# A change to a kernel

A Trainium2 kernel in raw Bass. Each change is traced through the code before it is run; then its result is given, and at the end why.

## The inputs

From the reference program:

~~~python
kernel_name = 'mk_seq_postln_d1_jaxref_r8_f053d9'
~~~

The reference program's inputs, by name, type and shape:

~~~text
L0_attn_q: float32 [4, 512, 128]
L0_attn_Wq: float32 [128, 128]
L0_attn_Wk: float32 [128, 128]
L0_attn_Wv: float32 [128, 128]
L0_attn_Wo: float32 [128, 128]
L0_attn_bo: float32 [128]
L0_ffn_Wqkv: float32 [6, 128, 3072]
L0_ffn_q_scale: float32 [6, 64]
L0_ffn_k_scale: float32 [6, 64]
L0_ffn_Wo: float32 [6, 1024, 128]
L0_ffn_ln_g: float32 [6, 128]
L0_ffn_ln_b: float32 [6, 128]
L0_ffn_W1: float32 [6, 128, 682]
L0_ffn_b1: float32 [6, 682]
L0_ffn_W2: float32 [6, 341, 128]
L0_ffn_b2: float32 [6, 128]
~~~

## The kernel

This version passes the check below. Parts that the changes do not touch are left out, as marked.

~~~python
from contextlib import ExitStack
import numpy as np
import concourse.bass as bass
from concourse import mybir
F32 = mybir.dt.float32
BF16 = mybir.dt.bfloat16
F16 = mybir.dt.float16
U16 = mybir.dt.uint16
ALU = mybir.AluOpType
ACT = mybir.ActivationFunctionType
AX = mybir.AxisListType
P = 128
B, L, C = 4, 512, 128
TPB = L // P
TPL = B * TPB
LN_EPS = 1e-5
XW = L + 8
# ... lines 18 to 23 left out
HEADS, DH = 16, 64
INNER = HEADS * DH
PAIRS = HEADS // 2
WIN = 32
WPT = P // WIN
FF = int(C * 4 * 2 / 3)
FCH = -(-FF // P)
BIAS = 2 * FF + FCH * P
FFN_COLS = BIAS + 2 * FCH + 3
STAGED = 3
GH = 4
# ... lines 35 to 42 stand in the diff
    with ExitStack() as ctx:
        def sb(name, shape, dt=F32):
            return ctx.enter_context(nc.sbuf_tensor(name, shape, dt))
        def sem(name):
            return ctx.enter_context(nc.semaphore(name))
        w_sb = sb("a_w", [P, 3 * C])
        wo_sb = sb("a_wo", [P, C])
        bo_sb = sb("a_bo", [P, C])
        relu_sb = sb("a_relu", [P, 2, P], F16)
        slope_sb = sb("a_slope", [P, AH, 2, P], F16)
        qT = sb("a_qT", [AROWS, AH, L], BF16)
# ... lines 54 to 66 left out
        prob = sb("a_prob", [P, 2, 4, L])
        oT = sb("a_oT", [P, L])
        rden = sb("a_rden", [P, TPB, 4])
# ... lines 70 to 72 left out
        stats = sb("a_stats", [P, TPB, 6])
        mv = sb("a_mv", [P, TPB, 2])
        rstd = sb("a_rstd", [P, TPB])
        x1 = sb("a_x1", [P, TPB, P])
# ... lines 77 to 80 left out
        loaded, boot, k_zero, step_ok = sem("a_loaded"), sem("a_boot"), sem("a_k_zero"), sem("a_step_ok")
        xT_mm, xT_ok, qkv_mm, qkv_ok, v_ok, split_ok, cut_ok, chain = map(
            sem, ["a_xT_mm", "a_xT_ok", "a_qkv_mm", "a_qkv_ok", "a_v_ok", "a_split_ok", "a_cut_ok", "a_chain"])
        turnq_mm, turnk_mm, qT_ok, kT_ok, p1_mm, max_ok, m_ok, m_mm, mT_ok, mrow_ok = map(
            sem, ["a_turnq_mm", "a_turnk_mm", "a_qT_ok", "a_kT_ok", "a_p1_mm", "a_max_ok", "a_m_ok", "a_m_mm",
                  "a_mT_ok", "a_mrow_ok"])
        sT_mm, exp_ok, o_mm, oT_ok, back_mm, rden_ok, o_ok, oc_mm, oc_ok, y_mm = map(
            sem, ["a_sT_mm", "a_exp_ok", "a_o_mm", "a_oT_ok", "a_back_mm", "a_rden_ok", "a_o_ok", "a_oc_mm", "a_oc_ok",
                  "a_y_mm"])
        sum_ok, res_ok, bn_ok, mv_ok, eps_ok, rstd_ok, x1_ok, x1T_mm, xw_ok = map(
            sem, ["a_sum_ok", "a_res_ok", "a_bn_ok", "a_mv_ok", "a_eps_ok", "a_rstd_ok", "a_x1_ok", "a_x1T_mm",
# ... lines 92 to 155 left out
            def scores(b, g, j, half):
                if j == 0 and half == 0:
                    pe.wait_ge(mrow_ok, (b * 4 + g + 1) * 48)
                u = 8 * g + 2 * j + half
                upto(pe, exp_ok, b, 32, u - 1)
                for n in range(2):
                    h = 4 * g + 2 * half + n
                    out = sT_bank[:, 2 * half + n, :]
                    pe.matmul(out, kT[:, h, j * P:(j + 1) * P], qT[:, h, :], start=True, stop=True)
                    for piece in range(SLOPE_PARTS[h]):
                        last = pe.matmul(out[:, j * P:(j + 1) * P], relu_sb[:, 1, :], slope_sb[:, h, piece, :],
                                         start=False, stop=True, skip_group_check=True)
                last.then_inc(sT_mm, 1)
# ... lines 169 to 186 left out
            def project(b):
                if b:
                    pe.wait_ge(xT_ok, b)
                for t in range(TPB):
                    last = pe.matmul(misc[:, t, :], x1_tok[:, b * TPB + t, :], ident[:], start=True, stop=True,
                                     is_transpose=True)
                last.then_inc(xT_mm, 1)
                pe.wait_ge(xT_ok, b + 1)
                if b:
                    pe.wait_ge(qkv_ok, 2 * b)
                for t in range(TPB):
                    last = pe.matmul(sT_bank[:, t, 0:3 * C], xT[:, b % 2, t, :], w_sb[:], start=True, stop=True)
                last.then_inc(qkv_mm, 1)
# ... lines 200 to 218 left out
            def project_out(b):
                upto(pe, oc_ok, b, 1, 1)
                for t in range(TPB):
                    last = pe.matmul(misc[:, t, :], ocT[:, t, :], wo_sb[:], start=True, stop=True)
                last.then_inc(y_mm, 1)
# ... lines 224 to 286 left out
            def copy(out, in_):
                return act.activation(out, in_, ACT.Copy)
# ... lines 289 to 495 left out
    to = wv_in[:, k].rearrange("p (q a d) -> p a q d", a=2, d=DH)[:, a]
    at = 2 * INNER + a * (INNER // 2)
    return to, wqkv[layer][:, at:at + INNER // 2].rearrange("p (q d) -> p q d", d=DH)
def fold_values(nc, wqkv, wo, wv_in, wo_in, loaded, wvo, ident):
    with ExitStack() as ctx:
# ... lines 501 to 503 left out
        turn_mm, wvT_ok, fold_mm, even_ok, odd_ok = (
            ctx.enter_context(nc.semaphore(n)) for n in ("v_turn_mm", "wvT_ok", "fold_mm", "wvo_even_ok", "wvo_odd_ok"))
# ... lines 506 to 516 left out
            def turn(l):
                pe.wait_ge(loaded[l % STAGED], 48 * (l // STAGED + 1))
                if l:
                    pe.wait_ge(wvT_ok, l)
                for p in range(PAIRS):
                    last = pe.matmul(turned[:, p, :], wv_in[:, l % STAGED, p * P:(p + 1) * P], ident[:], start=True, stop=True, is_transpose=True)
                last.then_inc(turn_mm, 1)
# ... lines 524 to 553 left out
def projection_block(wqk, wqkv, layer, part, half):
    to = wqk[:, layer % 2, part, half, :].rearrange("p (h d) -> p h d", d=DH // 2)
    columns = wqkv[layer][:, part * INNER:(part + 1) * INNER].rearrange("p (h g d) -> p g h d", g=2, d=DH // 2)
    return to, columns[:, half]
def local_layers(nc, args, state, held):
    (wqkv, ffn, qk_scales, rot_base, masks) = args
    x_shift, ident, halfneg, eps = state
    (wqk_sb, wvo, ffn_sb), (qk_loaded, ffn_loaded) = held
    with ExitStack() as ctx:
        def sb(name, shape, dt=F32):
            return ctx.enter_context(nc.sbuf_tensor(name, shape, dt))
        def ps(name, shape):
            return ctx.enter_context(nc.psum_tensor(name, shape, F32))
        def sem(name):
            return ctx.enter_context(nc.semaphore(name))
        w1_sb, w2_sb = ffn_sb[:, 0:2 * FF], ffn_sb[:, 2 * FF:2 * FF + FCH * P]
        b_lin, b_gate = (ffn_sb[:, BIAS + FCH * k:BIAS + FCH * (k + 1)] for k in range(2))
        b2_sb, ln_g, ln_b = (ffn_sb[:, BIAS + 2 * FCH + k:BIAS + 2 * FCH + k + 1] for k in range(3))
        scale_sb = sb("scale_sb", [P, 4, DEPTH])
        rot_sb = sb("rot_sb", [P, 4, L])
        mask_sb = sb("mask_sb", [P, 8, 2 * WIN])
        tiny = sb("tiny", [P, 1])
        same_head = sb("same_head", [P, P])
        pick_head = sb("pick_head", [P, GH])
        sq = sb("sq", [P, 2, L])
        sumk = sb("sumk", [P, L])
        sumq = sb("sumq", [P, L])
        rk = sb("rk", [P, L])
        rq = sb("rq", [P, 2, TPB * GH])
        rq8 = sb("rq8", [P, 2, TPB * GH])
        pk = sb("pk", [P, 4, L])
# ... lines 585 to 600 stand in the diff
        mv = sb("mv", [P, TPB, 2])
        rstd = sb("rstd", [P, TPB])
        xn = sb("xn", [P, TPB, P])
        xnT = sb("xnT", [P, L])
        hid = sb("hid", [P, FCH, L])
        bank_a = ps("bank_a", [P, 2, L])
        bank_z = ps("bank_z", [P, WPT, L])
        bank_y = ps("bank_y", [P, L])
        bank_f = ps("bank_f", [P, L])
# ... lines 610 to 623 stand in the diff
        kpad_in, qpair_in, prev_in = sem("kpad_in"), sem("qpair_in"), sem("prev_in")
        def after(eng, s, n, each=1):
            if n >= 0:
                eng.wait_ge(s, (n + 1) * each)
        def quarter(n):
            return 0 <= n < QUARTERS
        def unit_at(s, stage):
            u, left = divmod(s - LAG_FF - stage, GROUPS)
            return u if left == 0 and 0 <= u < UNITS else None
        def rows_at(s):
            u, left = divmod(s - 1, GROUPS)
            return u if left == 0 and 0 <= u < UNITS else None
        def layer_of(u):
            return u // B
        def cols(u, lo=0, hi=P, shift=0):
            at = (u % B) * XW + shift
            return x_shift[lo:hi, at:at + L]
        def tile_cols(u, t):
            at = (u % B) * XW + t * P
            return x_shift[:, at:at + P]
        block = ctx.enter_context(nc.Block())
        @block.sync
        def _(sp):
            for hh in range(GH):
                for part in range(2):
                    for half in range(2):
                        at = 2 * part * DH + half * (DH // 2)
                        sp.dma_start(scale_sb[32 * hh:32 * hh + 32, 2 * part + half, :],
                                     qk_scales.rearrange("a (l n) -> (a n) l", l=DEPTH)[at:at + DH // 2], allow_slow_non_contiguous=True
                                     ).then_inc(const_in, 16)
            sp.dma_start(rot_sb[:], rot_base).then_inc(const_in, 16)
            sp.dma_start(mask_sb[:], masks).then_inc(const_in, 16)
            def load_projection(layer):
                for part in range(2):
                    for half in range(2):
                        sp.dma_start(*projection_block(wqk_sb, wqkv, layer, part, half)).then_inc(qk_loaded, 16)
            def step(s):
# ... lines 661 to 679 stand in the diff
                    after(sp, xk_ok, u)
                    after(sp, z_mm, 4 * (u - 2) + 3)
                    sp.dma_start(xk_prev[WIN:P, u % 2], xk_own[0:P - WIN, u % 2]).then_inc(prev_in, 16)
                    sp.dma_start(xk_prev[0:WIN, u % 2, 1:TPB], xk_own[P - WIN:P, u % 2, 0:TPB - 1]).then_inc(prev_in, 16)
                layer, left = divmod(s, 16)
# ... lines 685 to 691 stand in the diff
            sp.wait_ge(prev_zero, 1)
            sp.wait_ge(kpad_zero, 1)
            for s in range(STEPS_ALL):
                step(s)
        @block.tensor
        def _(pe):
            def project(n, part, mm):
                u, g = divmod(n, GROUPS)
                for half in range(2):
                    last = pe.matmul(bank_a[:, half, :],
                                     wqk_sb[:, layer_of(u) % 2, part, half, g * P:(g + 1) * P], cols(u),
                                     start=True, stop=True)
                last.then_inc(mm, 1)
            def weigh_rows(n):
                u = n // GROUPS
                for t in range(TPB):
                    for c, rows in enumerate((xk_prev, xk_own)):
                        for w in range(WPT):
                            at = slice(WIN * w, WIN * w + WIN)
                            last = pe.matmul(bank_z[:, w, t * P:(t + 1) * P], rows[at, u % 2, t, :],
# ... lines 712 to 726 stand in the diff
                        for w in range(WPT):
# ... lines 728 to 735 stand in the diff
                n = min(P, FF - j * P)
                return pe.matmul(out[0:n, :], w1_sb[:, half * FF + j * P:half * FF + j * P + n], xnT[:],
                                 start=True, stop=True)
            def turn(out, tiles, mm):
                for t in range(TPB):
                    last = pe.matmul(out[:, t * P:(t + 1) * P], tiles(t), ident[:], start=True, stop=True,
# ... lines 742 to 749 stand in the diff
                    after(pe, sqq_ok, n - 1)
# ... lines 751 to 840 stand in the diff
        @block.scalar
# ... lines 842 to 909 stand in the diff
                step(s)
# ... lines 911 to 923 stand in the diff
                    after(pool, sumk_mm, n - 1)
                    pool.tensor_tensor(sumk[:], sq[:, 0, :], sq[:, 1, :], ALU.add).then_inc(sumk_ok, 1)
# ... lines 926 to 940 stand in the diff
                    pool.tensor_tensor(qfin[:, 1, :], pq[:, 2, :], pq[:, 3, :], ALU.add).then_inc(qfin_ok, 1)
            pool.memset(tiny[:], 1e-37)
            pool.memset(same_head[:], 0.0)
            pool.memset(pick_head[:], 0.0)
            pool.memset(xk_prev[:].rearrange("p a t c -> p (a t c)"), 0.0).then_inc(prev_zero, 1)
            pool.wait_ge(prev_zero, 1)
            for hh in range(GH):
                pool.memset(same_head[32 * hh:32 * hh + 32, 32 * hh:32 * hh + 32], 1.0)
                last = pool.memset(pick_head[32 * hh:32 * hh + 32, hh:hh + 1], 1.0)
            last.then_inc(const_ok, 1)
            for s in range(STEPS_ALL):
# ... lines 952 to 1043 stand in the diff
def last_norm(nc, out, x_shift, x1_tok, ident, halfneg, eps):
    out_v = out.rearrange("b (t p) c -> b p t c", p=P)
    with ExitStack() as ctx:
        def sb(name, shape, dt=F32):
            return ctx.enter_context(nc.sbuf_tensor(name, shape, dt))
        def sem(name):
            return ctx.enter_context(nc.semaphore(name))
        feat = sb("feat", [P, TPB, P])
        total = sb("total", [P, TPB, P])
        stats = sb("f_stats", [P, TPB, 6])
        mv = sb("f_mv", [P, TPB, 2])
        rstd = sb("f_rstd", [P, TPB])
        y = sb("f_y", [P, B, TPB, P])
        turned = ctx.enter_context(nc.psum_tensor("f_turned", [P, TPB, P], F32))
        feat_ok, turn_mm, sum_ok, bn_ok, mv_ok, eps_ok, rstd_ok, y_ok, stored = map(
            sem, ["feat_ok", "turn_mm", "sum_ok", "f_bn_ok", "f_mv_ok", "f_eps_ok", "f_rstd_ok", "f_y_ok", "stored"])
        block = ctx.enter_context(nc.Block())
        @block.scalar
        def _(act):
            for b in range(B):
# ... lines 1064 to 1069 left out
        def _(pe):
            for b in range(B):
# ... lines 1072 to 1079 left out
        def _(dve):
            for b in range(B):
# ... lines 1082 to 1084 left out
                dve.tensor_tensor(total[:], turned[:], x1_tok[:, b * TPB:(b + 1) * TPB, :], ALU.add).then_inc(sum_ok, 1)
# ... lines 1086 to 1092 left out
                last.then_inc(mv_ok, 1)
                dve.wait_ge(rstd_ok, b + 1)
# ... lines 1095 to 1099 left out
        def _(pool):
            for b in range(B):
                pool.wait_ge(mv_ok, b + 1)
                if b:
                    pool.wait_ge(y_ok, b)
                pool.tensor_tensor(rstd[:], mv[:, :, 1], eps[:], ALU.add).then_inc(eps_ok, 1)
                pool.wait_ge(eps_ok, b + 1)
# ... lines 1107 to 1116 left out
    half = np.arange(0, DH, 2, dtype=np.float32)
# ... lines 1118 to 1122 left out
    scale = np.power(base[None, :], power[:, None]).astype(np.float32)
    cos, sin = np.cos(freqs), np.sin(freqs)
# ... lines 1125 to 1130 left out
    ok = (j >= i) & (j <= i + WIN)
    first = ok & ~((np.arange(P)[:, None] < WIN) & (j < WIN))
# ... lines 1133 to 1137 left out
        part = (a.astype(np.float32).view(np.uint32) & np.uint32(0xFFFF0000)).view(np.float32)
# ... lines 1139 to 1152 left out
        back = np.where(tile > i, -1.0, 1.0)
        for part in three_parts(slope * inside):
# ... lines 1155 to 1158 left out
        for part in three_parts(np.broadcast_to(slope, (AH, L))):
# ... lines 1160 to 1172 left out
        def sb(name, shape, dt=F32):
            return ctx.enter_context(nc.sbuf_tensor(name, shape, dt))
# ... lines 1175 to 1183 left out
        qk_loaded, ffn_loaded = (ctx.enter_context(nc.semaphore(n)) for n in ("qk_loaded", "ffn_loaded"))
# ... lines 1185 to 1189 left out
        for part in range(2):
# ... lines 1191 to 1240 left out
~~~

## The check

Each version is built for the chip and then run in the instruction-level simulator with its race detector on. The run must end, and the outputs must be finite and agree with the reference within bounds. A version can fail by a data race, a semaphore race, a deadlock, NaN or inf, wrong values, a read of memory that it has not written, or a refusal by the build. The simulator fills memory that was never written with NaN and refuses most reads of bytes that still belong to an earlier tile. The race detector takes semaphore waits and drains, with what follows from them, as order. Queue order serves between TensorE's matmuls and transposes, except in the row-tile case below; on another engine it does not order a compute instruction's write after an earlier compute instruction's read, whatever the distance. It also counts as data races, when nothing orders them, two engines on one PSUM bank and 32-partition quadrant, reads included; two matmuls from different row tiles of one tiling mode into one bank and quadrant; and two Pool instructions in which different Q7 cores both read or both write the same 16 partitions, the cores being counted from each operand's start partition. A wait on an engine's compute instruction covers its earlier compute instructions. Most reads of SBUF or PSUM bytes last written under another tensor's name are refused, padding included.

## Change 1, to the kernel above

~~~diff
--- before.py
+++ after.py
@@ -35,8 +35,8 @@
 GROUPS = HEADS // GH
 UNITS = DEPTH * B
 QUARTERS = UNITS * GROUPS
-LAG_FF = 6
-STEPS_ALL = QUARTERS + 7
+LAG_FF = 7
+STEPS_ALL = QUARTERS + 9
 def alibi_attention(nc, args, state, first_weights):
     x, eye, wqkvT, woT, bo, q_const, k_const, relu_const, slope_const = args
     x_shift, x1_tok, ident, identb, halfneg, eps = state
@@ -585,16 +585,16 @@
         pq = sb("pq", [P, 4, L])
         kfin = sb("kfin", [P, 2, L])
         qfin = sb("qfin", [P, 2, L])
-        qpair = sb("qpair", [P, 2, 2, L])
-        kpad = sb("kpad", [P, 2, 2, 2, WIN + L])
-        s_in = sb("s_in", [P, TPB * GH, 2 * WIN])
+        qpair = sb("qpair", [P, 2, L])
+        kpad = sb("kpad", [P, 2, 2, WIN + L])
+        s_in = sb("s_in", [P, 2, TPB * GH, 2 * WIN])
         s_max = sb("s_max", [P, TPB * GH])
         lower = sb("lower", [P, 2, TPB * GH])
         prob = sb("prob", [P, 2, TPB * GH, 2 * WIN])
-        den = sb("den", [P, 2, TPB * GH])
+        den = sb("den", [P, TPB * GH])
         rden = sb("rden", [P, TPB * GH])
         pT = sb("pT", [P, 2, 2, TPB * GH, WIN])
-        zT = sb("zT", [P, WPT, TPB, GH, WIN])
+        zT = sb("zT", [P, 2, WPT, TPB, GH, WIN])
         xk_own = sb("xk_own", [P, 2, TPB, P])
         xk_prev = sb("xk_prev", [P, 2, TPB, P])
         stats = sb("stats", [P, TPB, 6])
@@ -610,14 +610,14 @@
         const_in, const_ok, prev_zero, kpad_zero = map(sem, ["const_in", "const_ok", "prev_zero", "kpad_zero"])
         k_mm, q_mm, sumk_mm, sumq_mm, s_mm, z_mm, y_mm = map(
             sem, ["k_mm", "q_mm", "sumk_mm", "sumq_mm", "s_mm", "z_mm", "y_mm"])
-        xk_mm, xt_mm, xnT_mm, gate1_mm, gate_mm, lin_mm, ff_mm = map(
-            sem, ["xk_mm", "xt_mm", "xnT_mm", "gate1_mm", "gate_mm", "lin_mm", "ff_mm"])
+        xk_mm, xt_mm, xnT_mm, gate_mm, lin_mm, ff_mm = map(
+            sem, ["xk_mm", "xt_mm", "xnT_mm", "gate_mm", "lin_mm", "ff_mm"])
         sqk_ok, sqq_ok, lnk_ok, rk_ok, lnq_ok, rq_ok, exp_ok, z01_ok, z23_ok, xk_ok, xnT_ok, gelu_ok = map(
             sem, ["sqk_ok", "sqq_ok", "lnk_ok", "rk_ok", "lnq_ok", "rq_ok", "exp_ok", "z01_ok", "z23_ok", "xk_ok",
                   "xnT_ok", "gelu_ok"])
         sqk0_ok, sqq0_ok, pk2_ok, pq2_ok = map(sem, ["sqk0_ok", "sqq0_ok", "pk2_ok", "pq2_ok"])
-        pk_ok, pq_ok, rden_ok, pT_ok, mask_ok, max_ok, rq8_ok, lower_ok = map(
-            sem, ["pk_ok", "pq_ok", "rden_ok", "pT_ok", "mask_ok", "max_ok", "rq8_ok", "lower_ok"])
+        pk_ok, pq_ok, floor_ok, den_ok, rden_ok, pT_ok, mask_ok, max_ok, rq8_ok, lower_ok = map(
+            sem, ["pk_ok", "pq_ok", "floor_ok", "den_ok", "rden_ok", "pT_ok", "mask_ok", "max_ok", "rq8_ok", "lower_ok"])
         xa_ok, xf_ok, bn_ok, mv_ok, xn_ok, hid_ok = map(sem, ["xa_ok", "xf_ok", "bn_ok", "mv_ok", "xn_ok", "hid_ok"])
         sumk_ok, sumq_ok, rotk_ok, kfin_ok, qfin_ok, pn_ok, eps_ok, rstd_ok = map(
             sem, ["sumk_ok", "sumq_ok", "rotk_ok", "kfin_ok", "qfin_ok", "pn_ok", "eps_ok", "rstd_ok"])
@@ -661,19 +661,19 @@
                 n = s
                 if quarter(n):
                     after(sp, kfin_ok, n)
-                    after(sp, s_mm, n - 2)
+                    after(sp, s_mm, n - 1)
                     for hh in range(GH):
                         p, e = hh // 2, hh % 2
                         for half in range(2):
                             to = 64 * e + 32 * half
-                            sp.dma_start(kpad[to:to + 32, n % 2, p, e, WIN:WIN + L],
+                            sp.dma_start(kpad[to:to + 32, p, e, WIN:WIN + L],
                                          kfin[32 * hh:32 * hh + 32, half, :]).then_inc(kpad_in, 16)
                     after(sp, qfin_ok, n)
                     for hh in range(GH):
                         p, e = hh // 2, hh % 2
                         for half in range(2):
                             to = 64 * e + 32 * half
-                            sp.dma_start(qpair[to:to + 32, n % 2, p, :],
+                            sp.dma_start(qpair[to:to + 32, p, :],
                                          qfin[32 * hh:32 * hh + 32, half, :]).then_inc(qpair_in, 16)
                 u = rows_at(s)
                 if u is not None:
@@ -685,7 +685,7 @@
                 if left == 2 and layer + 1 < DEPTH:
                     after(sp, q_mm, 16 * layer - 1)
                     load_projection(layer + 1)
-                layer, left = divmod(s - 22, 16)
+                layer, left = divmod(s - 4 * B - LAG_FF - 2, 16)
                 if left == 0 and 0 <= layer < DEPTH - 1:
                     after(sp, xf_ok, B * layer + B - 1)
                     sp.dma_start(ffn_sb[:], ffn[layer + 1]).then_inc(ffn_loaded, 16)
@@ -712,15 +712,15 @@
                                              pT[at, n % 2, c, t * GH:(t + 1) * GH, :].rearrange("p h q -> p (h q)"),
                                              start=(c == 0), stop=(c == 1), skip_group_check=True)
                 last.then_inc(z_mm, 1)
-            def project_out(n, heads):
+            def project_out(n):
                 u, g = divmod(n, GROUPS)
-                for hh in heads:
+                for hh in range(GH):
                     last = pe.matmul(bank_y[:].rearrange("p (t w q) -> p t w q", w=WPT, q=WIN),
                                      wvo[:, layer_of(u), GH * g + hh, :],
-                                     zT[:, :, :, hh, :].rearrange("p w t q -> p t w q"),
+                                     zT[:, n % 2, :, :, hh, :].rearrange("p w t q -> p t w q"),
                                      start=(g == 0 and hh == 0), stop=(g == GROUPS - 1 and hh == GH - 1),
                                      skip_group_check=True)
-                return last
+                last.then_inc(y_mm, 1)
             def scores(n):
                 for t in range(TPB):
                     for p in range(2):
@@ -728,8 +728,8 @@
                             at = t * P + w * WIN
                             c = (t % 2) * 2 * P + p * P
                             last = pe.matmul(bank_z[WIN * w:WIN * w + WIN, t // 2, c:c + P],
-                                             qpair[:, n % 2, p, at:at + WIN],
-                                             kpad[:, n % 2, p, :, at:at + 2 * WIN], start=True, stop=True,
+                                             qpair[:, p, at:at + WIN],
+                                             kpad[:, p, :, at:at + 2 * WIN], start=True, stop=True,
                                              skip_group_check=True)
                 last.then_inc(s_mm, 1)
             def first_half(out, u, half, j):
@@ -742,8 +742,8 @@
                                      is_transpose=True)
                 last.then_inc(mm, 1)
             def step(s):
-                n, c, e = s, s - 1, s - 3
-                u_sum, u_norm, u_gate, u_out = (unit_at(s, k) for k in range(4))
+                n, c, e, h = s, s - 1, s - 3, s - 4
+                u_sum, u_back, u_gate, u_lin, u_out = (unit_at(s, k) for k in (1, 2, 3, 4, 5))
                 u_rows = rows_at(s)
                 if quarter(n):
                     after(pe, qk_loaded, layer_of(n // GROUPS), 64)
@@ -751,90 +751,77 @@
                     after(pe, pq_ok, n - 1)
                     after(pe, xf_ok, n // GROUPS - B)
                     project(n, 1, k_mm)
-                if quarter(e):
-                    after(pe, pT_ok, e)
-                    after(pe, mask_ok, min(e + 1, QUARTERS - 1))
-                    u = e // GROUPS
-                    after(pe, xk_ok, u)
-                    after(pe, prev_in, u, 32)
-                    v = unit_at(s - 1, 1)
+                if quarter(c):
+                    after(pe, sumq_ok, c)
+                    after(pe, floor_ok, c)
+                    v = unit_at(s - 1, 3)
                     if v is not None:
-                        after(pe, xnT_ok, v)
-                    v = unit_at(s - 1, 2)
+                        after(pe, gelu_ok, v)
+                    v = unit_at(s - 1, 4)
                     if v is not None:
                         after(pe, hid_ok, v)
-                    v = unit_at(s - 1, 3)
-                    if v is not None:
-                        after(pe, xf_ok, v)
-                    v = rows_at(s - 1)
-                    if v is not None:
-                        after(pe, xk_ok, v)
-                    weigh_rows(e)
+                    for t in range(TPB):
+                        last = pe.matmul(bank_f[:, t * GH:(t + 1) * GH], sumq[:, t * P:(t + 1) * P], pick_head[:],
+                                         start=True, stop=True, skip_group_check=True)
+                    last.then_inc(sumq_mm, 1)
+                    after(pe, kpad_in, c, 128)
+                    after(pe, qpair_in, c, 128)
+                    after(pe, z01_ok, c - 3)
+                    scores(c)
                 if quarter(n):
                     after(pe, sqk_ok, n)
                     after(pe, pk_ok, n)
                     project(n, 0, q_mm)
-                if quarter(e):
-                    after(pe, z01_ok, e)
-                    after(pe, z23_ok, e)
-                    if e % GROUPS == 0:
-                        after(pe, xa_ok, e // GROUPS - 1)
-                    project_out(e, (0, 1))
-                if quarter(n):
                     after(pe, sumk_ok, n)
                     after(pe, lnq_ok, n - 1)
-                    v = unit_at(s, 1)
+                    pe.matmul(bank_f[:], same_head[:], sumk[:], start=True, stop=True).then_inc(sumk_mm, 1)
+                for stage, back, ok in ((2, 0, xn_ok), (2, 1, xnT_ok), (3, 1, gelu_ok), (4, 1, hid_ok), (5, 1, xf_ok)):
+                    v = unit_at(s - back, stage)
                     if v is not None:
-                        after(pe, xn_ok, v)
-                    v = unit_at(s - 1, 2)
-                    if v is not None:
-                        after(pe, hid_ok, v)
-                    pe.matmul(bank_f[:], same_head[:], sumk[:], start=True, stop=True).then_inc(sumk_mm, 1)
+                        after(pe, ok, v)
                 if quarter(e):
-                    project_out(e, (2, 3)).then_inc(y_mm, 1)
-                if u_norm is not None:
-                    after(pe, xn_ok, u_norm)
+                    after(pe, pT_ok, e)
+                    after(pe, mask_ok, min(c, QUARTERS - 1))
+                    after(pe, xk_ok, e // GROUPS)
+                    after(pe, prev_in, e // GROUPS, 32)
+                    weigh_rows(e)
+                if quarter(h):
+                    after(pe, z01_ok, h)
+                    after(pe, z23_ok, h)
+                    if h % GROUPS == 0:
+                        after(pe, xa_ok, h // GROUPS - 1)
+                    project_out(h)
+                if quarter(e):
+                    after(pe, z23_ok, e)
+                if u_sum is not None:
+                    after(pe, xa_ok, u_sum)
+                    turn(bank_z[:, 2, :], lambda t: tile_cols(u_sum, t), xt_mm)
+                if u_rows is not None:
+                    turn(bank_z[:, 2, :], lambda t: tile_cols(u_rows, t), xk_mm)
+                if u_back is not None:
+                    after(pe, xn_ok, u_back)
                     turn(bank_z[:, 3, :], lambda t: xn[:, t, :], xnT_mm)
-                if u_rows is not None:
-                    turn(bank_z[:, 3, :], lambda t: tile_cols(u_rows, t), xk_mm)
+                if u_gate is not None:
+                    after(pe, ffn_loaded, layer_of(u_gate), 16)
+                    after(pe, xnT_ok, u_gate)
+                    after(pe, floor_ok, min(n, QUARTERS - 1))
+                    for j in range(FCH):
+                        last = first_half((bank_z[:, 2, :], bank_z[:, 3, :], bank_f)[j], u_gate, 1, j)
+                    last.then_inc(gate_mm, 1)
+                if u_lin is not None:
+                    after(pe, gelu_ok, u_lin)
+                    after(pe, floor_ok, min(n, QUARTERS - 1))
+                    after(pe, lnq_ok, min(c, QUARTERS - 1))
+                    for j in range(FCH):
+                        last = first_half((bank_z[:, 2, :], bank_z[:, 3, :], bank_f)[j], u_lin, 0, j)
+                    last.then_inc(lin_mm, 1)
                 if u_out is not None:
                     after(pe, hid_ok, u_out)
                     for j in range(FCH):
                         m = min(P, FF - j * P)
-                        last = pe.matmul(bank_z[:, 2, :], w2_sb[0:m, j * P:(j + 1) * P], hid[0:m, j, :],
+                        last = pe.matmul(bank_z[:, 3, :], w2_sb[0:m, j * P:(j + 1) * P], hid[0:m, j, :],
                                          start=(j == 0), stop=(j == FCH - 1))
                     last.then_inc(ff_mm, 1)
-                if u_gate is not None:
-                    after(pe, ffn_loaded, layer_of(u_gate), 16)
-                    after(pe, xnT_ok, u_gate)
-                    first_half(bank_z[:, 2, :], u_gate, 1, 0)
-                    first_half(bank_z[:, 3, :], u_gate, 1, 1).then_inc(gate1_mm, 1)
-                    after(pe, lnk_ok, min(n, QUARTERS - 1))
-                    first_half(bank_f, u_gate, 1, 2).then_inc(gate_mm, 1)
-                if quarter(c):
-                    after(pe, kpad_in, c, 128)
-                    after(pe, qpair_in, c, 128)
-                    after(pe, z01_ok, c - 2)
-                    scores(c)
-                if quarter(n):
-                    after(pe, sumq_ok, n)
-                    after(pe, lnk_ok, n)
-                    if u_gate is not None:
-                        after(pe, gelu_ok, u_gate)
-                    for t in range(TPB):
-                        last = pe.matmul(bank_f[:, t * GH:(t + 1) * GH], sumq[:, t * P:(t + 1) * P], pick_head[:],
-                                         start=True, stop=True, skip_group_check=True)
-                    last.then_inc(sumq_mm, 1)
-                if u_sum is not None:
-                    after(pe, xa_ok, u_sum)
-                    after(pe, lnq_ok, min(n, QUARTERS - 1))
-                    turn(bank_f, lambda t: tile_cols(u_sum, t), xt_mm)
-                if u_gate is not None:
-                    after(pe, gelu_ok, u_gate)
-                    after(pe, lnq_ok, min(n, QUARTERS - 1))
-                    for j in range(FCH):
-                        last = first_half((bank_z[:, 2, :], bank_z[:, 3, :], bank_f)[j], u_gate, 0, j)
-                    last.then_inc(lin_mm, 1)
             pe.wait_ge(const_ok, 1)
             for s in range(STEPS_ALL):
                 step(s)
@@ -842,68 +829,69 @@
         def _(act):
             def copy(out, in_):
                 return act.activation(out, in_, ACT.Copy)
+            def exponentials(n, lo, hi):
+                for i in range(lo, hi):
+                    last = act.activation(prob[:, n % 2, i, :], s_in[:, n % 2, i, :], ACT.Exp,
+                                          bias=lower[:, n % 2, i:i + 1], scale=rq8[:, n % 2, i:i + 1])
+                return last
             def step(s):
-                n, c, e = s, s - 1, s - 3
-                u_norm, u_gate = unit_at(s, 1), unit_at(s, 2)
+                n, c, d, e = s, s - 1, s - 2, s - 3
+                u_back, u_gelu = unit_at(s, 2), unit_at(s, 4)
                 u_rows = rows_at(s)
+                if u_gelu is not None:
+                    act.preload_act_table(ACT.Gelu)
+                    after(act, gate_mm, u_gelu)
+                    after(act, ff_mm, u_gelu - 1)
+                    for j, bank in ((2, bank_f), (0, bank_z[:, 2, :]), (1, bank_z[:, 3, :])):
+                        m = min(P, FF - j * P)
+                        last = act.activation(hid[0:m, j, :], bank[0:m, :], ACT.Gelu, bias=b_gate[0:m, j:j + 1])
+                    last.then_inc(gelu_ok, 1)
+                    act.preload_act_table_set("natural_log_exp_and_others")
+                if quarter(d):
+                    after(act, lower_ok, d)
+                    after(act, pT_ok, d - 2)
+                    after(act, den_ok, d - 2)
+                    exponentials(d, 0, 5)
                 if quarter(n):
                     after(act, k_mm, n)
                     after(act, sumq_ok, n - 1)
                     act.activation(sq[:, 0, :], bank_a[:, 0, :], ACT.Square).then_inc(sqk0_ok, 1)
+                if quarter(c):
+                    after(act, sumq_mm, c)
+                    after(act, rq8_ok, c - 2)
+                    act.activation(rq[:, c % 2], bank_f[:, 0:TPB * GH], ACT.Ln, bias=tiny[:]).then_inc(lnq_ok, 1)
+                    after(act, lnq_ok, c)
+                    act.activation(rq[:, c % 2], rq[:, c % 2], ACT.Exp, scale=-0.5).then_inc(rq_ok, 1)
+                if quarter(n):
                     after(act, pk2_ok, n)
                     act.activation(sq[:, 1, :], bank_a[:, 1, :], ACT.Square).then_inc(sqk_ok, 1)
-                if quarter(e):
-                    after(act, z_mm, e)
-                    after(act, y_mm, e - 1)
-                    z = zT[:].rearrange("p w t h q -> p w (t h q)")
-                    copy(z[:, 0:2, :], bank_z[:, 0:2, :]).then_inc(z01_ok, 1)
-                    copy(z[:, 2:4, :], bank_z[:, 2:4, :]).then_inc(z23_ok, 1)
+                if quarter(d):
+                    exponentials(d, 5, TPB * GH).then_inc(exp_ok, 1)
                 if quarter(n):
                     after(act, q_mm, n)
                     after(act, sumk_ok, n)
                     act.activation(sq[:, 0, :], bank_a[:, 0, :], ACT.Square).then_inc(sqq0_ok, 1)
                     after(act, pq2_ok, n)
                     act.activation(sq[:, 1, :], bank_a[:, 1, :], ACT.Square).then_inc(sqq_ok, 1)
-                    after(act, sumk_mm, n)
-                    after(act, kfin_ok, n - 1)
-                    act.activation(rk[:], bank_f[:], ACT.Ln, bias=tiny[:]).then_inc(lnk_ok, 1)
+                    after(act, floor_ok, n)
+                    act.activation(rk[:], rk[:], ACT.Ln).then_inc(lnk_ok, 1)
                     after(act, lnk_ok, n)
                     act.activation(rk[:], rk[:], ACT.Exp, scale=-0.5).then_inc(rk_ok, 1)
-                if u_norm is not None:
-                    after(act, ffn_loaded, layer_of(u_norm), 16)
-                    after(act, xnT_mm, u_norm)
-                    after(act, lin_mm, u_norm - 1)
-                    act.activation(xnT[:], bank_z[:, 3, :], ACT.Identity, bias=ln_b, scale=ln_g).then_inc(xnT_ok, 1)
+                if quarter(e):
+                    after(act, z_mm, e)
+                    after(act, y_mm, e - 2)
+                    z = zT[:, e % 2].rearrange("p w t h q -> p w (t h q)")
+                    copy(z[:, 0:2, :], bank_z[:, 0:2, :]).then_inc(z01_ok, 1)
+                    copy(z[:, 2:4, :], bank_z[:, 2:4, :]).then_inc(z23_ok, 1)
                 if u_rows is not None:
                     after(act, xk_mm, u_rows)
                     after(act, z_mm, 4 * (u_rows - 2) + 3)
-                    copy(xk_own[:, u_rows % 2].rearrange("p t c -> p (t c)"), bank_z[:, 3, :]).then_inc(xk_ok, 1)
-                if u_gate is not None:
-                    act.preload_act_table(ACT.Gelu)
-                    after(act, gate1_mm, u_gate)
-                    after(act, ff_mm, u_gate - 1)
-                    for j, bank in enumerate((bank_z[:, 2, :], bank_z[:, 3, :], bank_f)):
-                        m = min(P, FF - j * P)
-                        if j == 2:
-                            after(act, gate_mm, u_gate)
-                        last = act.activation(hid[0:m, j, :], bank[0:m, :], ACT.Gelu, bias=b_gate[0:m, j:j + 1])
-                    last.then_inc(gelu_ok, 1)
-                    act.preload_act_table_set("natural_log_exp_and_others")
-                if quarter(n):
-                    after(act, sumq_mm, n)
-                    after(act, rq8_ok, n - 2)
-                    act.activation(rq[:, n % 2], bank_f[:, 0:TPB * GH], ACT.Ln, bias=tiny[:]).then_inc(lnq_ok, 1)
-                    after(act, lnq_ok, n)
-                    act.activation(rq[:, n % 2], rq[:, n % 2], ACT.Exp, scale=-0.5).then_inc(rq_ok, 1)
-                if quarter(c):
-                    after(act, lower_ok, c)
-                    after(act, pT_ok, c - 2)
-                    after(act, rden_ok, c - 2)
-                    for i in range(TPB * GH):
-                        last = act.activation(prob[:, c % 2, i, :], s_in[:, i, :], ACT.Exp,
-                                              bias=lower[:, c % 2, i:i + 1], scale=rq8[:, c % 2, i:i + 1],
-                                              accum_out=den[:, c % 2, i:i + 1])
-                    last.then_inc(exp_ok, 1)
+                    copy(xk_own[:, u_rows % 2].rearrange("p t c -> p (t c)"), bank_z[:, 2, :]).then_inc(xk_ok, 1)
+                if u_back is not None:
+                    after(act, ffn_loaded, layer_of(u_back), 16)
+                    after(act, xnT_mm, u_back)
+                    after(act, lin_mm, u_back - 1)
+                    act.activation(xnT[:], bank_z[:, 3, :], ACT.Identity, bias=ln_b, scale=ln_g).then_inc(xnT_ok, 1)
             act.preload_act_table_set("natural_log_exp_and_others")
             act.wait_ge(const_ok, 1)
             for s in range(STEPS_ALL):
@@ -911,13 +899,18 @@
         @block.gpsimd
         def _(pool):
             def step(s):
-                n, d = s, s - 2
-                u_norm = unit_at(s, 1)
-                if u_norm is not None:
-                    after(pool, mv_ok, u_norm)
-                    after(pool, xn_ok, u_norm - 1)
+                n, e = s, s - 3
+                u_back = unit_at(s, 2)
+                if quarter(e):
+                    after(pool, rden_ok, e)
+                    pool.tensor_tensor(prob[:, e % 2], prob[:, e % 2],
+                                       rden[:].unsqueeze(2).broadcast_to([P, TPB * GH, 2 * WIN]),
+                                       ALU.mult).then_inc(pn_ok, 1)
+                if u_back is not None:
+                    after(pool, mv_ok, u_back)
+                    after(pool, xn_ok, u_back - 1)
                     pool.tensor_tensor(rstd[:], mv[:, :, 1], eps[:, 0:TPB], ALU.add).then_inc(eps_ok, 1)
-                    after(pool, eps_ok, u_norm)
+                    after(pool, eps_ok, u_back)
                     pool.tensor_tensor(rstd[:], rstd[:], halfneg[:, 0:TPB], ALU.pow).then_inc(rstd_ok, 1)
                 if quarter(n):
                     after(pool, sqk_ok, n)
@@ -926,15 +919,14 @@
                     after(pool, pk_ok, n)
                     pool.tensor_tensor(pk[:, 0, :], pk[:, 0, :], pk[:, 1, :], ALU.subtract)
                     pool.tensor_tensor(pk[:, 2, :], pk[:, 2, :], pk[:, 3, :], ALU.add).then_inc(rotk_ok, 1)
-                if quarter(d):
-                    after(pool, rden_ok, d)
-                    pool.tensor_tensor(prob[:, d % 2], prob[:, d % 2],
-                                       rden[:].unsqueeze(2).broadcast_to([P, TPB * GH, 2 * WIN]),
-                                       ALU.mult).then_inc(pn_ok, 1)
-                if quarter(n):
                     after(pool, sqq_ok, n)
                     after(pool, sumq_mm, n - 1)
                     pool.tensor_tensor(sumq[:], sq[:, 0, :], sq[:, 1, :], ALU.add).then_inc(sumq_ok, 1)
+                    after(pool, rk_ok, n)
+                    after(pool, rotk_ok, n)
+                    after(pool, kpad_in, n - 1, 128)
+                    pool.tensor_tensor(kfin[:, 0, :], rk[:], pk[:, 0, :], ALU.mult)
+                    pool.tensor_tensor(kfin[:, 1, :], rk[:], pk[:, 2, :], ALU.mult).then_inc(kfin_ok, 1)
                     after(pool, pq_ok, n)
                     after(pool, qpair_in, n - 1, 128)
                     pool.tensor_tensor(qfin[:, 0, :], pq[:, 0, :], pq[:, 1, :], ALU.subtract)
@@ -952,92 +944,99 @@
                 step(s)
         @block.vector
         def _(dve):
-            def products(n, part, out, mm, first_square, second_ok, ok):
-                after(dve, mm, n)
+            def factors(n, part):
                 layer = layer_of(n // GROUPS)
                 first, second = (scale_sb[:, 2 * part + half, layer:layer + 1] for half in range(2))
-                cos, sin = rot_sb[:, 2 * part, :], rot_sb[:, 2 * part + 1, :]
-                x1, x2 = bank_a[:, 0, :], bank_a[:, 1, :]
-                dve.scalar_tensor_tensor(out[:, 1, :], x2, second, sin, ALU.mult, ALU.mult)
-                dve.scalar_tensor_tensor(out[:, 2, :], x2, second, cos, ALU.mult, ALU.mult).then_inc(second_ok, 1)
-                after(dve, first_square, n)
-                dve.scalar_tensor_tensor(out[:, 0, :], x1, first, cos, ALU.mult, ALU.mult)
-                dve.scalar_tensor_tensor(out[:, 3, :], x1, first, sin, ALU.mult, ALU.mult).then_inc(ok, 1)
+                return first, second, rot_sb[:, 2 * part, :], rot_sb[:, 2 * part + 1, :]
+            def second_products(n, part, out):
+                first, second, cos, sin = factors(n, part)
+                dve.scalar_tensor_tensor(out[:, 1, :], bank_a[:, 1, :], second, sin, ALU.mult, ALU.mult)
+                return dve.scalar_tensor_tensor(out[:, 2, :], bank_a[:, 1, :], second, cos, ALU.mult, ALU.mult)
+            def first_products(n, part, out):
+                first, second, cos, sin = factors(n, part)
+                dve.scalar_tensor_tensor(out[:, 0, :], bank_a[:, 0, :], first, cos, ALU.mult, ALU.mult)
+                return dve.scalar_tensor_tensor(out[:, 3, :], bank_a[:, 0, :], first, sin, ALU.mult, ALU.mult)
             def step(s):
-                n, c, d = s, s - 1, s - 2
-                u_sum, u_norm, u_gate, u_out = (unit_at(s, k) for k in range(4))
+                n, c, d, e = s, s - 1, s - 2, s - 3
+                u_add, u_sum, u_back, u_lin, u_out = (unit_at(s, k) for k in (0, 1, 2, 4, 5))
                 if quarter(n):
+                    after(dve, k_mm, n)
                     after(dve, kfin_ok, n - 1)
-                    products(n, 1, pk, k_mm, sqk0_ok, pk2_ok, pk_ok)
+                    second_products(n, 1, pk).then_inc(pk2_ok, 1)
+                    after(dve, sqk0_ok, n)
+                    first_products(n, 1, pk).then_inc(pk_ok, 1)
+                if quarter(e):
+                    after(dve, pn_ok, e)
+                    after(dve, z_mm, e - 2)
+                    dve.transpose(pT[:, e % 2].rearrange("p k h q -> p h k q"),
+                                  prob[:, e % 2].rearrange("p h (k n) -> p h k n", n=WIN)).then_inc(pT_ok, 1)
+                if u_back is not None:
+                    after(dve, rstd_ok, u_back)
+                    after(dve, xnT_mm, u_back - 1)
+                    for t in range(TPB):
+                        last = dve.tensor_scalar(xn[:, t, :], bank_z[:, 2, t * P:(t + 1) * P], mv[:, t, 0:1],
+                                                 rstd[:, t:t + 1], ALU.subtract, ALU.mult)
+                    last.then_inc(xn_ok, 1)
+                if quarter(c):
+                    after(dve, s_mm, c)
+                    after(dve, exp_ok, c - 2)
+                    dve.tensor_tensor(s_in[:, c % 2, 0:8, :], bank_z[:, 0, :].rearrange("p (h n) -> p h n", n=2 * WIN),
+                                      mask_sb[:], ALU.add)
+                    dve.tensor_tensor(s_in[:, c % 2, 8:16, :],
+                                      bank_z[:, 1, :].rearrange("p (h n) -> p h n", n=2 * WIN),
+                                      mask_sb[:, 4:5, :].broadcast_to([P, 8, 2 * WIN]), ALU.add).then_inc(mask_ok, 1)
+                if quarter(n):
+                    after(dve, q_mm, n)
+                    after(dve, qfin_ok, n - 1)
+                    second_products(n, 0, pq).then_inc(pq2_ok, 1)
+                    after(dve, sumk_mm, n)
+                    after(dve, kfin_ok, n - 1)
+                    dve.tensor_scalar(rk[:], bank_f[:], 1e-24, None, ALU.max).then_inc(floor_ok, 1)
+                    after(dve, sqq0_ok, n)
+                    first_products(n, 0, pq).then_inc(pq_ok, 1)
+                if quarter(c):
+                    after(dve, mask_ok, c)
+                    dve.tensor_reduce(s_max[:], s_in[:, c % 2], AX.X, ALU.max, negate=True).then_inc(max_ok, 1)
+                    after(dve, rq_ok, c)
+                    dve.tensor_scalar(rq8[:, c % 2], rq[:, c % 2], 1e12, 8.0, ALU.min, ALU.mult).then_inc(rq8_ok, 1)
+                    after(dve, max_ok, c)
+                    after(dve, rq8_ok, c)
+                    dve.tensor_tensor(lower[:, c % 2], s_max[:], rq8[:, c % 2], ALU.mult).then_inc(lower_ok, 1)
                 if quarter(d):
                     after(dve, exp_ok, d)
+                    dve.tensor_reduce(den[:], prob[:, d % 2], AX.X, ALU.add).then_inc(den_ok, 1)
+                    after(dve, den_ok, d)
                     after(dve, pn_ok, d - 1)
-                    dve.reciprocal(rden[:], den[:, d % 2]).then_inc(rden_ok, 1)
-                if u_norm is not None:
-                    after(dve, rstd_ok, u_norm)
-                    after(dve, xnT_mm, u_norm - 1)
-                    for t in range(TPB):
-                        last = dve.tensor_scalar(xn[:, t, :], bank_f[:, t * P:(t + 1) * P], mv[:, t, 0:1],
-                                                 rstd[:, t:t + 1], ALU.subtract, ALU.mult)
-                    last.then_inc(xn_ok, 1)
-                if quarter(n):
-                    after(dve, qfin_ok, n - 1)
-                    products(n, 0, pq, q_mm, sqq0_ok, pq2_ok, pq_ok)
-                    after(dve, rk_ok, n)
-                    after(dve, rotk_ok, n)
-                    after(dve, kpad_in, n - 1, 128)
-                    for half in range(2):
-                        last = dve.scalar_tensor_tensor(kfin[:, half, :], rk[:], 1e12, pk[:, 2 * half, :],
-                                                        ALU.min, ALU.mult)
-                    last.then_inc(kfin_ok, 1)
-                if u_sum is not None:
-                    after(dve, y_mm, 4 * u_sum + 3)
-                    lo, hi = cols(u_sum, 0, 64), cols(u_sum, 64, P, 1)
-                    dve.tensor_tensor(lo, bank_y[0:64, :], lo, ALU.add)
-                    dve.tensor_tensor(hi, bank_y[64:P, :], hi, ALU.add).then_inc(xa_ok, 1)
+                    dve.reciprocal(rden[:], den[:]).then_inc(rden_ok, 1)
                 if u_out is not None:
                     after(dve, ff_mm, u_out)
                     lo, hi = cols(u_out, 0, 64), cols(u_out, 64, P, 1)
-                    dve.scalar_tensor_tensor(lo, bank_z[0:64, 2, :], b2_sb[0:64], lo, ALU.add, ALU.add)
-                    dve.scalar_tensor_tensor(hi, bank_z[64:P, 2, :], b2_sb[64:P], hi, ALU.add,
+                    dve.scalar_tensor_tensor(lo, bank_z[0:64, 3, :], b2_sb[0:64], lo, ALU.add, ALU.add)
+                    dve.scalar_tensor_tensor(hi, bank_z[64:P, 3, :], b2_sb[64:P], hi, ALU.add,
                                              ALU.add).then_inc(xf_ok, 1)
-                if quarter(d):
-                    after(dve, pn_ok, d)
-                    after(dve, z_mm, d - 2)
-                    dve.transpose(pT[:, d % 2].rearrange("p k h q -> p h k q"),
-                                  prob[:, d % 2].rearrange("p h (k n) -> p h k n", n=WIN)).then_inc(pT_ok, 1)
-                if quarter(c):
-                    after(dve, s_mm, c)
-                    after(dve, exp_ok, c - 1)
-                    dve.tensor_tensor(s_in[:, 0:8, :], bank_z[:, 0, :].rearrange("p (h n) -> p h n", n=2 * WIN),
-                                      mask_sb[:], ALU.add)
-                    dve.tensor_tensor(s_in[:, 8:16, :], bank_z[:, 1, :].rearrange("p (h n) -> p h n", n=2 * WIN),
-                                      mask_sb[:, 4:5, :].broadcast_to([P, 8, 2 * WIN]), ALU.add).then_inc(mask_ok, 1)
-                    after(dve, rq_ok, c)
-                    dve.tensor_scalar(rq8[:, c % 2], rq[:, c % 2], 1e12, 8.0, ALU.min, ALU.mult).then_inc(rq8_ok, 1)
-                    after(dve, mask_ok, c)
-                    dve.tensor_reduce(s_max[:], s_in[:], AX.X, ALU.max, negate=True).then_inc(max_ok, 1)
-                    after(dve, max_ok, c)
-                    after(dve, rq8_ok, c)
-                    dve.tensor_tensor(lower[:, c % 2], s_max[:], rq8[:, c % 2], ALU.mult).then_inc(lower_ok, 1)
+                if u_add is not None:
+                    after(dve, y_mm, 4 * u_add + 3)
+                    lo, hi = cols(u_add, 0, 64), cols(u_add, 64, P, 1)
+                    dve.tensor_tensor(lo, bank_y[0:64, :], lo, ALU.add)
+                    dve.tensor_tensor(hi, bank_y[64:P, :], hi, ALU.add).then_inc(xa_ok, 1)
                 if u_sum is not None:
                     after(dve, xt_mm, u_sum)
                     after(dve, xn_ok, u_sum - 1)
                     for t in range(TPB):
-                        last = dve.bn_stats(stats[:, t, :], bank_f[:, t * P:(t + 1) * P])
+                        last = dve.bn_stats(stats[:, t, :], bank_z[:, 2, t * P:(t + 1) * P])
                     last.then_inc(bn_ok, 1)
                     after(dve, bn_ok, u_sum)
                     for t in range(TPB):
                         last = dve.bn_aggr(mv[:, t, :], stats[:, t, :])
                     last.then_inc(mv_ok, 1)
-                if u_gate is not None:
-                    after(dve, lin_mm, u_gate)
+                if u_lin is not None:
+                    after(dve, lin_mm, u_lin)
                     for j, bank in enumerate((bank_z[:, 2, :], bank_z[:, 3, :], bank_f)):
                         m = min(P, FF - j * P)
                         last = dve.scalar_tensor_tensor(hid[0:m, j, :], bank[0:m, :], b_lin[0:m, j:j + 1],
                                                         hid[0:m, j, :], ALU.add, ALU.mult)
                     last.then_inc(hid_ok, 1)
-            dve.memset(kpad[:].rearrange("p a b c n -> p (a b c n)"), 0.0).then_inc(kpad_zero, 1)
+            dve.memset(kpad[:].rearrange("p a b n -> p (a b n)"), 0.0).then_inc(kpad_zero, 1)
             dve.wait_ge(const_in, 16 * 18)
             for s in range(STEPS_ALL):
                 step(s)
~~~

### Trace

1. Hunks in order.
   - `LAG_FF` goes 6→7 and `STEPS_ALL` to Q+9 (Q = `QUARTERS`).
   - `qpair`, `kpad` and `den` lose a slot. `s_in` and `zT` gain one.
   - `gate1_mm` goes; `floor_ok` and `den_ok` come.
   - SP: `kpad`/`qpair` DMAs wait `s_mm` n-1, and the FFN load sits at s-4B-LAG_FF-2.
   - PE: `project_out` is whole and at h=s-4; scores use the single slots; the step is reordered. The norm turn moves to `bank_z` 2, xnT stays in 3, rows go to 2, ff to 3.
   - ACT: exponentials are split, gelu moves to stage 4, `rk` Ln runs in place.
   - Pool: `kfin` moves here, and the `prob` multiply goes to e.
   - DVE: floor into `rk`, `den` reduction, transpose at e, new stages.

2. Stages. `unit_at(s,k)` holds at s=4u+7+k: add 4u+7, sum 4u+8, back 4u+9, gate 4u+10, gelu/lin 4u+11, out 4u+12. `project_out(4u+3)` runs at 4u+7, the step of add. The last unit has 4u=Q-4, so out falls at Q+8, the last of Q+9 steps.

3. `kpad`, one slot. Scores(n-1) run in PE step n after `kpad_in` and `qpair_in` reach 128n. SP then passes `s_mm` n-1 and writes for n; both sets of DMAs follow that wait. Pool waits `kpad_in` n-1 before rewriting `kfin`, and `qpair_in` n-1 before `qfin`. Increments for n therefore cannot fill the wait for n-1. Each p gets partitions 0..127 of `qpair`. In `kpad` the untouched parts are zero from the memset, and SP waits `kpad_zero`.

4. `kfin` on Pool reads `rk` after `rk_ok` and `pk` after `rotk_ok`, whose instruction also covers the earlier subtract. DVE rewrites `pk` and `rk` only after `kfin_ok` n-1. All operands are SBUF, and both instructions cover all 128 partitions. Flooring at 1e-24 and taking the power -1/2 gives a ceiling of 1e12, the old min.

5. `bank_f`. In step s PE writes sumq(c) after `floor_ok` c and, where needed, `gelu_ok` or `hid_ok`. ACT reads it, and sumk(n) waits `lnq_ok` n-1. DVE floors it. Gate waits `floor_ok`, lin waits `gelu_ok`. Can the tail gate at Q+2 overwrite sumq(Q-1), written at Q, before its Ln? No `lnq_ok` wait stands there, but `xnT_ok` of that unit comes from ACT step Q+1, after the Ln of step Q, so the read is complete.

6. Banks 0 and 1. Scores(1) at s=2 have no preceding `weigh_rows` with its `mask_ok` wait. Is the mask read of quarter 0 over? PE waits `floor_ok` 1; DVE issues that floor in step 1 after mask(0). Covered. In the steady state scores(c) wait `z01_ok` c-3, the copy of step s-1, and `weigh_rows(e)` waits `mask_ok` c. Those waits also separate full-row matmuls from the 32-row tiles.

7. Banks 2 and 3, by s mod 4.
   - 0: sum turn in 2, ff in 3, both after `z23_ok` e.
   - 1: xn reads 2, and PE waits `xn_ok` before `weigh_rows`; then rows in 2 and xnT in 3.
   - 2: `xnT_ok`, weigh, gate.
   - 3: `gelu_ok`, weigh, lin.
   - 0 again: `hid_ok`. The next 1 waits `xf_ok`.

8. The removed `rows_at(s - 1)` wait. At s=4u+2 `weigh_rows(4u-1)` overwrites bank 2, yet its `xk_ok` wait names unit u-1. Is the ACT copy for u finished? In this same step PE has passed `after(pe, lnq_ok, n - 1)`; ACT issues lnq(4u+1) in its step 4u+2, after the copy of step 4u+1. A wait on an engine's compute instruction covers its earlier compute instructions. n=4u+2 is always a valid quarter. Safe.

9. `bank_a`. DVE takes half 1 while ACT squares half 0. ACT waits `pk2_ok`/`pq2_ok` and DVE waits `sqk0_ok`/`sqq0_ok` before swapping halves. Projections wait on both engines' results. `sq[:,0]` is rewritten only after `sumq_ok` or `sumk_ok`.

10. Softmax buffers. `s_in[c%2]`, `rq8` and `lower` are rewritten after `exp_ok` c-2. `s_max` written at c versus lower(c-1): `mask_ok` c lies behind that instruction on DVE. `den` is read by the reciprocal of d-1; `pn_ok` e, waited at the top of the step, follows `rden_ok` of d-1. `rden` waits `pn_ok` d-1. `prob` is rewritten after `pT_ok` and `den_ok` d-2. Transpose(e) waits `pn_ok` e and `z_mm` e-2. `zT[e%2]` waits `y_mm` e-2.

11. FFN and residual. `mv` waits `xn_ok` u-1, `rstd` the same, xn waits `xnT_mm` u-1, xnT waits `lin_mm` u-1. Gelu waits `ff_mm` u-1 before `hid`. `bank_y` restarts at h=4(u+1), behind `xa_ok` u. The next layer projects unit u+4 at 4u+16, after `xf_ok` u from step 4u+12. `xk_own` and `xk_prev` keep their `z_mm` guards, and the first weigh of a unit is at 4u+3, two steps after the rows.

12. FFN load. The last xf of layer l is at 16l+24 and the load at 16l+25. ACT needs it in that very step, for `u_back`. Does SP wait on something behind that ACT wait? SP first needs `kfin_ok` n, `qfin_ok` n and `xk_ok`. ACT supplies `rk_ok` and the rows copy earlier in the step than `u_back`, and PE turns rows before xnT. No cycle.

13. Cycles within one step. PE k → ACT/DVE first squares and products; PE sumq and scores → ACT rq, DVE mask; PE q → DVE second products, ACT squares; PE sumk → DVE floor → ACT `rk`. ACT issues sqq0 before waiting `floor_ok`, and DVE floors before waiting `sqq0_ok`. PE weigh needs the transpose, whose `pn_ok` e rests on `rden_ok` e from DVE step s-1. At residue 1 xn needs only `mv_ok` of the previous step. `exp_ok` d comes before ACT's wait on `q_mm`. Everything advances.

14. Space. `kpad` frees 8704 bytes and `qpair` 4096 per partition; `zT` adds 8192 and `s_in` 4096. `den` shrinks. The total falls. The new DVE floor has one PSUM input, within the rule the Trainium skill gives in "PSUM — Partial Sum Buffer".

15. Weighing. No fault was found. The riskiest access is the weigh overwrite of bank 2 one step after the rows turn, with its explicit wait removed; `after(pe, lnq_ok, n - 1)` closes it. The forecast is a pass, with residual risk in the dense reordering.

Verdict before the run: it passes the check (chance of passing: 87 in 100).

### Result

The version passed the check. It also gave the right result on a Trainium2 chip.

## Why change 1 passed

A near version failed with a data race:

~~~text
PsumBankConflict: PSUM bank conflict (core 0): DVE READ(bank_z) and the earlier PE WRITE(bank_z) both use PSUM bank 4, partitions 0-31, and nothing orders them: the earlier instruction is PE instruction #10024 and engine DVE is only synchronized with PE instructions through #10020.
Prior Instruction I-16379 :  PE Matmult out=[dt.float32@bank_z_set+1408:[[2048, 128], [1, 128]]] in=[dt.float32@ident_set:[[128, 128], [1, 128]], dt.float32@x_shift_set+1944:[[2080, 128], [1, 128]]] start_tensor_calc=True stop_tensor_calc=True is_transpose=True tile_size=(128, 128) tile_position=(0, 0)  update:S[xt_mm]++1
[cut]
~~~

From that version to this one:

~~~diff
--- before.py
+++ after.py
@@ -776,4 +776,8 @@
                     after(pe, lnq_ok, n - 1)
                     pe.matmul(bank_f[:], same_head[:], sumk[:], start=True, stop=True).then_inc(sumk_mm, 1)
+                for stage, back, ok in ((2, 0, xn_ok), (2, 1, xnT_ok), (3, 1, gelu_ok), (4, 1, hid_ok), (5, 1, xf_ok)):
+                    v = unit_at(s - back, stage)
+                    if v is not None:
+                        after(pe, ok, v)
                 if quarter(e):
                     after(pe, pT_ok, e)
@@ -781,22 +785,4 @@
                     after(pe, xk_ok, e // GROUPS)
                     after(pe, prev_in, e // GROUPS, 32)
-                    v = unit_at(s, 2)
-                    if v is not None:
-                        after(pe, xn_ok, v)
-                    v = unit_at(s - 1, 2)
-                    if v is not None:
-                        after(pe, xnT_ok, v)
-                    v = unit_at(s - 1, 3)
-                    if v is not None:
-                        after(pe, gelu_ok, v)
-                    v = unit_at(s - 1, 4)
-                    if v is not None:
-                        after(pe, hid_ok, v)
-                    v = unit_at(s - 1, 5)
-                    if v is not None:
-                        after(pe, xf_ok, v)
-                    v = rows_at(s - 1)
-                    if v is not None:
-                        after(pe, xk_ok, v)
                     weigh_rows(e)
                 if quarter(h):
~~~

The riskiest place is the pipeline tail, where quarters have run out but units have not. With Q = `QUARTERS`, lin of the second-to-last unit runs at Q+3. PE then writes `bank_z` 2 and DVE reads it for `hid`. At Q+4 PE overwrites `bank_z[:, 2, :]` with the sum turn of the last unit. There `quarter(e)` is false, so neither `weigh_rows` nor its waits run, `after(pe, z23_ok, e)` included. What holds the turn back is the `(4, 1, hid_ok)` entry of the loop, which stands outside any `quarter` test.

The near version kept `after(pe, hid_ok, v)` inside `if quarter(e)`. Its message fits. The write at +1408 with `x_shift_set+1944` is tile 3 of a unit with `u % B` = 3, updating `xt_mm`. #10024 is the fourth turn matmul, and #10020 is likely the last lin matmul, through `lin_mm`. The DVE read is likely the `hid` product; the message does not name its step. `u_out` waits for `hid_ok` too, but only after the turn.

The deciding rule, that two engines on one bank and quadrant need an order, comes from the check. The Trainium skill's page "PSUM — Partial Sum Buffer" says the same of the hardware.

The trace in hindsight. The forecast was right. Step 7 decided it by listing `hid_ok` before the next residue 0, though it never ran the tail where that wait stands alone. Its "both after `z23_ok` e" is false at s = Q+4 and Q+8: e is Q+1 and Q+5, so that wait is skipped. Step 13's "xn needs only `mv_ok` of the previous step" is too narrow: xn waits `rstd_ok` and `xnT_mm` u-1, and Pool first passes `rden_ok` e while e is a quarter; all of these are still met. Step 15 named the mid-run bank 2 overwrite as riskiest. That closure recounts correctly, but the near failure was at the tail. The byte counts of step 14 recount. The pass settles step 15's doubt about the reordering.

To carry over. When a software pipeline is re-staged, run the drain steps by hand: for each PSUM bank reuse there, check that the protecting wait is not inside a condition, such as `if quarter(e)`, that has already turned false.
